# A change to a kernel

A Trainium2 kernel in Tile for eight cores. Each change is traced through the code before it is run; then its result is given, and at the end why.

## The inputs

From the reference program:

~~~python
kernel_name = 'mk_prb_d2_jaxref_r4_c83c49'
~~~

The reference program's inputs, by name, type and shape, before any split over the cores:

~~~text
L0_attn_x: bfloat16 [4, 2048, 256]
L0_attn_Wa: bfloat16 [256, 256]
L0_attn_Wx: bfloat16 [256, 256]
L0_attn_ba: bfloat16 [256]
L0_attn_bx: bfloat16 [256]
L0_attn_Lam: bfloat16 [256]
L0_ffn_Wq: bfloat16 [256, 1024]
L0_ffn_bq: bfloat16 [1024]
L0_ffn_Wk: bfloat16 [256, 1024]
L0_ffn_bk: bfloat16 [1024]
L0_ffn_Wv: bfloat16 [256, 1024]
L0_ffn_bv: bfloat16 [1024]
L0_ffn_Wr: bfloat16 [256, 16]
L0_ffn_br: bfloat16 [16]
L0_ffn_Wo: bfloat16 [256, 256]
L0_ffn_bo: bfloat16 [256]
L1_attn_W_q: bfloat16 [256, 256]
L1_attn_b_q: bfloat16 [256]
L1_attn_W_k: bfloat16 [256, 256]
L1_attn_b_k: bfloat16 [256]
L1_attn_W_v: bfloat16 [256, 256]
L1_attn_b_v: bfloat16 [256]
L1_attn_W_o: bfloat16 [256, 256]
L1_attn_b_o: bfloat16 [256]
L1_ffn_W_r: bfloat16 [256, 256]
L1_ffn_W_k: bfloat16 [256, 256]
L1_ffn_W_v: bfloat16 [256, 256]
L1_ffn_mu_r: bfloat16 [256]
L1_ffn_mu_k: bfloat16 [256]
~~~

## The kernel

This version passes the check below.

~~~python
import math
import numpy as np
from concourse import bass, mybir
from concourse.masks import make_identity
F32 = mybir.dt.float32
BF = mybir.dt.bfloat16
I32 = mybir.dt.int32
U32 = mybir.dt.uint32
AF = mybir.ActivationFunctionType
OP = mybir.AluOpType
ds = bass.ds
LN8 = math.log(8.0)
def input_shard_spec():
    return {
        "L0_attn_x": (("core_a", "core_b"), None, None),
        "L0_attn_Wa": (None, "hbm"),
        "L0_attn_Wx": (None, "hbm"),
        "L0_attn_ba": ("hbm",),
        "L0_attn_bx": ("hbm",),
        "L0_attn_Lam": ("hbm",),
    }
def kernel(tc, ins, outs):
    nc = tc.nc
    out = outs[0]
    ins = {k: v[tuple(slice(None) for _ in v.shape)] for k, v in ins.items()}
    V, S, G, PE = nc.vector, nc.scalar, nc.gpsimd, nc.tensor
    pid = nc.partition_id()
    par = pid % 2
    b2 = (pid // 2) * 2
    partner = b2 + (1 - par)
    mask_np = np.zeros((2, 128, 64), np.float32)
    jj_, cc_ = np.meshgrid(np.arange(64), np.arange(64), indexing="ij")
    for p_ in range(2):
        mask_np[p_, :64] = jj_ <= cc_
        mask_np[p_, 64:] = (jj_ <= cc_) if p_ == 1 else (jj_ < cc_)
    me_np = np.zeros((128, 2), np.float32)
    for e_ in range(2):
        me_np[:, e_] = np.where((np.arange(128) // 16) % 2 == e_, 0.25, 0.0)
    mask_d = nc.inline_tensor(mask_np)
    me_d = nc.inline_tensor(me_np)
    from contextlib import ExitStack
    with ExitStack() as es:
        cp = es.enter_context(tc.sbuf_pool(name="const", bufs=1))
        ap_ = es.enter_context(tc.sbuf_pool(name="act", bufs=1))
        wp = es.enter_context(tc.sbuf_pool(name="work", bufs=2))
        pp = es.enter_context(tc.psum_pool(name="ps", bufs=1))
        s_es = ExitStack()
        es.callback(s_es.close)
        s_pool = [s_es.enter_context(tc.psum_pool(name="psS0", bufs=3))]
        def psS():
            return s_pool[0].tile([128, 2, 512], F32, name="S", tag="S", bufs=3)
        def psS1():
            return s_pool[0].tile([128, 3, 512], F32, name="S1", tag="S1", bufs=2)
        def switch_spool():
            s_es.close()
            s_pool[0] = s_es.enter_context(tc.psum_pool(name="psS1", bufs=2, reuse_waits="tile"))
        def psA():
            return pp.tile([128, 512], F32, name="acc", tag="acc", bufs=1)
        def psM(shape=(128, 512), dt=F32):
            return pp.tile(list(shape), dt, name="m", tag="m", bufs=1)
        ET = mybir.EngineType
        ms = ExitStack()
        es.callback(ms.close)
        ms.enter_context(tc.manual_schedule(engines={ET.PE, ET.Activation, ET.DVE}))
        PB = 7
        identf = cp.tile([128, 128], F32, name="identf")
        make_identity(nc, identf[:])
        ident = cp.tile([128, 128], BF, name="ident")
        V.tensor_copy(ident[:], identf[:])
        epad = cp.tile([128, 384], BF, name="epad")
        G.memset(epad[:], 0.0)
        G.tensor_copy(epad[:, 128:256], identf[:])
        ones = cp.tile([128, 128], BF, name="ones")
        G.memset(ones[:], 1.0)
        onesf = cp.tile([128, 128], F32, name="onesf")
        G.memset(onesf[:], 1.0)
        quarter = cp.tile([128, 1], F32, name="quarter")
        G.memset(quarter[:], 0.25)
        wz = wp.tile([128, 512], BF, name="wz", tag="ts3", bufs=1)
        G.memset(wz[:], 0.0)
        warm = psS()
        for i in range(30):
            PE.matmul(warm[:, i % 2, :], lhsT=wz[:, 0:128], rhs=wz[:], start=True, stop=True)
        eps = cp.tile([128, 1], F32, name="eps")
        G.memset(eps[:], 1e-5)
        dum = cp.tile([128, 1], F32, name="dum")
        S.activation(dum[:], eps[:], AF.Sqrt)
        hl8 = cp.tile([128, 1], F32, name="hl8")
        G.memset(hl8[:], -0.5 * LN8)
        x_all = ap_.tile([128, 2, 8, 256], BF, name="x_all")
        xv = ins["L0_attn_x"].flatten().rearrange("(n p two c) -> p two n c", n=8, p=128, two=2, c=256)
        for n in range(0, 8, 2):
            nc.sync.dma_start(out=x_all[:, 0, n:n + 2, :], in_=xv[:, 0, n:n + 2, :])
            S.dma_start(out=x_all[:, 1, n:n + 2, :], in_=xv[:, 1, n:n + 2, :])
        def load(eng, name, shape, src, dt=BF):
            t = cp.tile(shape, dt, name="c_" + name)
            eng.dma_start(out=t[:], in_=src)
            return t
        k2 = lambda a: a.rearrange("(k p) n -> p k n", p=128)
        row = lambda a: a.rearrange("(o n) -> o n", o=1)
        col2 = lambda a: a.rearrange("(k p) -> p k", p=128)
        Wa = load(nc.sync, "Wa", [128, 2, 128], k2(ins["L0_attn_Wa"][:, :]))
        Wx = load(nc.sync, "Wx", [128, 2, 128], k2(ins["L0_attn_Wx"][:, :]))
        rgc = cp.tile([128, 3], BF, name="rgc")
        for i, n in enumerate(["L0_attn_ba", "L0_attn_bx", "L0_attn_Lam"]):
            nc.sync.dma_start(out=rgc[:, i:i + 1], in_=ins[n].rearrange("(p o) -> p o", o=1))
        Wr = load(nc.sync, "Wr", [128, 2, 16], k2(ins["L0_ffn_Wr"][:, :]))
        br = load(nc.sync, "br", [1, 16], row(ins["L0_ffn_br"]))
        Wqkv = ap_.tile([128, 3, 2, 1024], BF, name="Wqkv", tag="ev")
        Wq = Wqkv[:, 0]
        nc.sync.dma_start(out=Wq, in_=k2(ins["L0_ffn_Wq"][:, :]))
        Wk = Wqkv[:, 1]
        nc.sync.dma_start(out=Wk, in_=k2(ins["L0_ffn_Wk"][:, :]))
        Wv = Wqkv[:, 2]
        nc.sync.dma_start(out=Wv, in_=k2(ins["L0_ffn_Wv"][:, :]))
        b3 = ap_.tile([1, 3, 1024], BF, name="b3", tag="t6")
        for i, n in enumerate(["L0_ffn_bq", "L0_ffn_bk", "L0_ffn_bv"]):
            nc.sync.dma_start(out=b3[:, i, :], in_=row(ins[n]))
        Wo = load(nc.sync, "Wo", [128, 2, 256], k2(ins["L0_ffn_Wo"][:, :]))
        bo = load(nc.sync, "bo", [1, 256], row(ins["L0_ffn_bo"]))
        W1q = load(nc.sync, "W1q", [128, 2, 256], k2(ins["L1_attn_W_q"][:, :]))
        W1k = load(nc.sync, "W1k", [128, 2, 256], k2(ins["L1_attn_W_k"][:, :]))
        W1v = load(nc.sync, "W1v", [128, 2, 256], k2(ins["L1_attn_W_v"][:, :]))
        W1o = load(nc.sync, "W1o", [128, 2, 256], k2(ins["L1_attn_W_o"][:, :]))
        Fr = load(nc.sync, "Fr", [128, 2, 256], k2(ins["L1_ffn_W_r"][:, :]))
        Fk = load(nc.sync, "Fk", [128, 2, 256], k2(ins["L1_ffn_W_k"][:, :]))
        Fv = load(nc.sync, "Fv", [128, 2, 256], k2(ins["L1_ffn_W_v"][:, :]))
        c1b = cp.tile([128, 5, 2], BF, name="c1b")
        for i, n in enumerate(["L1_attn_b_q", "L1_attn_b_k", "L1_attn_b_v", "L1_ffn_mu_r", "L1_ffn_mu_k"]):
            nc.sync.dma_start(out=c1b[:, i, :], in_=col2(ins[n]))
        b1o = load(nc.sync, "b1o", [1, 256], row(ins["L1_attn_b_o"]))
        maskb = load(G, "maskb", [128, 64], mask_d[ds(par, 1), :, :].rearrange("o p c -> p (o c)"))
        me = load(G, "me", [128, 2], me_d[:, :], F32)
        def newton_rstd(var, n):
            v = wp.tile([128, n], F32, name="nr_v", tag="nr_v%d" % n)
            V.tensor_scalar(v[:], var, 1e-5, None, OP.add)
            ti = wp.tile([128, n], I32, name="nr_t", tag="nr_t%d" % n)
            V.tensor_scalar(ti[:], v[:].bitcast(I32), 1, None, OP.logical_shift_right)
            y = wp.tile([128, n], F32, name="nr_y", tag="nr_y%d" % n)
            V.tensor_scalar(y[:].bitcast(I32), ti[:], -1.0, 1597463007.0, OP.mult, OP.add)
            V.tensor_scalar(v[:], v[:], -0.5, None, OP.mult)
            a = wp.tile([128, n], F32, name="nr_a", tag="nr_a%d" % n)
            for _ in range(3):
                V.tensor_tensor(a[:], y[:], y[:], OP.mult)
                V.tensor_tensor(a[:], a[:], v[:], OP.mult)
                V.scalar_tensor_tensor(y[:], a[:], 1.5, y[:], OP.add, OP.mult)
            return y
        ab = cp.tile([128, 3], F32, name="ab")
        am = cp.tile([128, 1], F32, name="am")
        wrf = cp.tile([128, 2, 16], F32, name="wrf")
        G.tensor_copy(wrf[:], Wr[:])
        G.tensor_scalar(ab[:], rgc[:], 0.5, None, OP.mult)
        xnT = ap_.tile([128, 2, 2, 1024], BF, name="xnT", tag="t_xnT")
        xn = ap_.tile([128, 2, 8, 256], BF, name="xn", tag="t_xn")
        mv = cp.tile([128, 2, 8, 2], F32, name="mv")
        ssq = cp.tile([128, 5, 2], F32, name="ssq")
        junk = wp.tile([128, 256], BF, name="junk", tag="ts2")
        on_act = [(0, 1), (1, 1), (0, 3), (1, 3), (0, 5)]
        for a, (t, n) in enumerate(on_act):
            S.activation(junk[:], x_all[:, t, n, :], AF.Square, accum_out=ssq[:, a, 1:2])
            S.activation(junk[:], x_all[:, t, n, :], AF.Identity, accum_out=ssq[:, a, 0:1])
        for n in range(8):
            for t in range(2):
                if (t, n) not in on_act:
                    st = wp.tile([128, 6], F32, name="bn", tag="bn", bufs=4)
                    V.bn_stats(st[:], x_all[:, t, n, :])
                    V.bn_aggr(mv[:, t, n, :], st[:])
        V.tensor_scalar(ssq[:], ssq[:], 1.0 / 256, None, OP.mult)
        m2 = cp.tile([128, 5], F32, name="m2")
        V.tensor_tensor(m2[:], ssq[:, :, 0], ssq[:, :, 0], OP.mult)
        V.tensor_tensor(ssq[:, :, 1], ssq[:, :, 1], m2[:], OP.subtract)
        V.tensor_scalar(ssq[:, :, 1], ssq[:, :, 1], 0.0, None, OP.max)
        V.tensor_copy(mv[:, :, 1:5:2, :], ssq[:, 0:4, :].rearrange("p (n t) s -> p t n s", t=2))
        V.tensor_copy(mv[:, 0, 5, :], ssq[:, 4, :])
        sd = cp.tile([128, 16], F32, name="sd")
        S.activation(sd[:].rearrange("p (t n) -> p t n", t=2), mv[:, :, :, 1], AF.Sqrt, bias=eps[:])
        rs = cp.tile([128, 16], F32, name="rs")
        V.reciprocal(rs[:], sd[:])
        nmr = cp.tile([128, 16], F32, name="nmr")
        V.scalar_tensor_tensor(nmr[:].rearrange("p (t n) -> p t n", t=2), mv[:, :, :, 0], -1.0,
                               rs[:].rearrange("p (t n) -> p t n", t=2), OP.mult, OP.mult)
        xm_ps = psA()
        cnt = 0
        for t in range(2):
            for n0 in (0, 4):
                for n in range(n0, n0 + 4):
                    j = t * 8 + n
                    if n in (1, 4, 6):
                        S.activation(xn[:, t, n, :], x_all[:, t, n, :], AF.Identity, bias=nmr[:, j:j + 1],
                                     scale=rs[:, j:j + 1])
                    else:
                        V.tensor_scalar(xn[:, t, n, :], x_all[:, t, n, :], mv[:, t, n, 0:1], rs[:, j:j + 1],
                                        OP.subtract, OP.mult)
        S.activation(am[:], ab[:, 2:3], AF.Tanh)
        for t in range(2):
            for n0 in (0, 4):
                tp = s_pool[0].tile([128, 2, 4, 128], BF, name="tpS", tag="S", bufs=3)
                for n in range(4):
                    for k in range(2):
                        PE.transpose(tp[:, k, n, :], xn[:, t, n0 + n, k * 128:(k + 1) * 128], ident[:])
                        PE.matmul(xm_ps[:, k:k + 1], lhsT=xn[:, t, n0 + n, k * 128:(k + 1) * 128],
                                  rhs=ones[:, 0:1], start=(cnt == 0 and k == 0), stop=(cnt == 15),
                                  skip_group_check=True)
                    cnt += 1
                dst = xnT[:, :, t, n0 * 128:(n0 + 4) * 128].rearrange("p k (n c) -> p k n c", n=4)
                if n0 == 0:
                    S.copy(dst, tp[:])
                else:
                    V.tensor_copy(dst, tp[:])
        tha = ap_.tile([128, 2, 1024], F32, name="tha", tag="b8a")
        thu = ap_.tile([128, 2, 2, 1024], BF, name="thu", tag="b8d")
        sqbt = ap_.tile([128, 2, 2048], BF, name="sqbt", tag="b8e")
        thx, u = thu[:, 0], thu[:, 1]
        sq, bt = sqbt[:, 0, :], sqbt[:, 1, :]
        atat = ap_.tile([128, 2, 2048], F32, name="atat", tag="b16")
        at, at2 = atat[:, 0, :], atat[:, 1, :]
        def gate(W, o, bi, t):
            ps = psS()
            for h in range(2):
                for k in range(2):
                    PE.matmul(ps[:, h, :], lhsT=W[:, k, :], rhs=xnT[:, k, t, h * 512:(h + 1) * 512],
                              start=(k == 0), stop=(k == 1))
            S.activation(o[:, t, :], ps[:].rearrange("p a b -> p (a b)"), AF.Tanh, bias=ab[:, bi:bi + 1], scale=0.5)
        G.tensor_scalar(am[:], am[:], 0.5, 0.5, OP.mult, OP.add)
        G.tensor_scalar(am[:], am[:], 1.0, None, OP.min)
        xm = cp.tile([128, 2], F32, name="xm")
        V.tensor_copy(xm[:], xm_ps[:, 0:2])
        lg_ps = psM()
        for k in range(2):
            PE.matmul(lg_ps[0:1, 0:16], lhsT=xm[:, k:k + 1], rhs=wrf[:, k, :], start=(k == 0), stop=(k == 1))
        rt = cp.tile([1, 64], F32, name="rt")
        lg = rt[:, 0:16]
        V.scalar_tensor_tensor(lg, lg_ps[0:1, 0:16], 1.0 / 2048, br[:], OP.mult, OP.add)
        l8 = rt[:, 16:24]
        V.max(l8, lg)
        idx = cp.tile([1, 8], U32, name="idx")
        V.max_index(idx[:], l8, lg)
        V.tensor_scalar(rt[:, 24:25], l8[:, 0:1], -1.0, None, OP.mult)
        e16 = cp.tile([1, 16], F32, name="e16")
        S.activation(e16[:], lg, AF.Exp, bias=rt[:, 24:25], accum_out=rt[:, 25:26])
        S.activation(rt[:, 28:32], l8[:, 0:4], AF.Exp, bias=rt[:, 24:25])
        hs = [nc.values_load(idx[0:1, j:j + 1], min_val=0, max_val=15) for j in range(4)]
        Wqs = cp.tile([128, 2, 4, 64], BF, name="Wqs")
        Wks = cp.tile([128, 2, 4, 64], BF, name="Wks")
        Wvs = cp.tile([128, 2, 4, 64], BF, name="Wvs")
        bsr = cp.tile([1, 3, 4, 64], BF, name="bsr")
        for j in range(2):
            V.tensor_copy(Wqs[:, :, j, :], Wq[:, :, ds(hs[j] * 64, 64)])
            V.tensor_copy(Wks[:, :, j, :], Wk[:, :, ds(hs[j] * 64, 64)])
        for j in range(4):
            G.tensor_copy(bsr[:, :, j, :], b3[:, :, ds(hs[j] * 64, 64)])
        V.reciprocal(rt[:, 26:27], rt[:, 25:26])
        V.tensor_scalar(rt[:, 27:28], rt[:, 26:27], -1.0, None, OP.mult)
        S.activation(rt[:, 36:40], rt[:, 28:32], AF.Exp, scale=rt[:, 26:27], bias=rt[:, 27:28],
                     accum_out=rt[:, 33:34])
        S.activation(rt[:, 34:35], rt[:, 27:28], AF.Exp)
        V.scalar_tensor_tensor(rt[:, 35:36], rt[:, 34:35], 12.0, rt[:, 33:34], OP.mult, OP.add)
        V.reciprocal(rt[:, 32:33], rt[:, 35:36])
        g = rt[:, 40:44]
        V.tensor_scalar(g, rt[:, 36:40], rt[:, 32:33], None, OP.mult)
        gate(Wa, tha, 0, 0)
        gate(Wa, tha, 0, 1)
        gate(Wx, thx, 1, 0)
        for j in range(2, 4):
            V.tensor_copy(Wqs[:, :, j, :], Wq[:, :, ds(hs[j] * 64, 64)])
            V.tensor_copy(Wks[:, :, j, :], Wk[:, :, ds(hs[j] * 64, 64)])
        g_ps = psM()
        for i in range(3):
            for pr in range(2):
                PE.matmul(g_ps[:, 6 + i * 2 + pr:7 + i * 2 + pr],
                          lhsT=bsr[0:1, i, 2 * pr:2 * pr + 2, :].rearrange("p a b -> p (a b)"),
                          rhs=ones[0:1, 0:1], start=True, stop=True, skip_group_check=True)
        PE.matmul(g_ps[:, 0:4], lhsT=onesf[0:1, 0:128], rhs=g, start=True, stop=True, skip_group_check=True)
        PE.matmul(g_ps[0:64, 4:6], lhsT=onesf[0:1, 0:64], rhs=rt[:, 40:44:2], start=True, stop=True,
                  skip_group_check=True, tile_position=(0, 0))
        PE.matmul(g_ps[64:128, 4:6], lhsT=onesf[0:1, 0:64], rhs=rt[:, 41:44:2], start=True, stop=True,
                  skip_group_check=True, tile_position=(0, 64))
        gb = cp.tile([128, 12], F32, name="gb")
        V.tensor_copy(gb[:], g_ps[:, 0:12])
        gall = gb[:, 0:6]
        bsel = gb[:, 6:12].rearrange("p (a b) -> p a b", a=3)
        g2 = cp.tile([128, 2], F32, name="g2")
        V.scalar_tensor_tensor(g2[:], gall[:, 4:6], 0.125, gall[:, 4:6], OP.mult, OP.mult)
        for j in range(4):
            V.tensor_scalar(Wvs[:, :, j, :], Wv[:, :, ds(hs[j] * 64, 64)], gall[:, j:j + 1], None, OP.mult)
        QT = ap_.tile([128, 2, 1024], BF, name="QT")
        KT = ap_.tile([128, 2, 2048], BF, name="KT")
        V0 = ap_.tile([128, 16, 256], BF, name="V0")
        def projQ(pr, hlist=(0, 1)):
            for h in hlist:
                ps = psM()
                for k in range(2):
                    PE.matmul(ps[:], lhsT=Wqs[:, k, 2 * pr:2 * pr + 2, :].rearrange("p a b -> p (a b)"),
                              rhs=xnT[:, k, ds(par, 1), h * 512:(h + 1) * 512], start=(k == 0), stop=(k == 1))
                V.tensor_scalar(QT[:, pr, h * 512:(h + 1) * 512], ps[:], bsel[:, 0, pr:pr + 1], g2[:, pr:pr + 1],
                                OP.add, OP.mult)
        def projK(pr, q, ps=None):
            ps = psM() if ps is None else ps
            for k in range(2):
                PE.matmul(ps[:], lhsT=Wks[:, k, 2 * pr:2 * pr + 2, :].rearrange("p a b -> p (a b)"),
                          rhs=xnT[:, k, q // 2, (q % 2) * 512:(q % 2 + 1) * 512], start=(k == 0), stop=(k == 1))
            V.tensor_scalar(KT[:, pr, q * 512:(q + 1) * 512], ps[:], bsel[:, 1, pr:pr + 1], None, OP.add)
        def projV(kt0):
            ps = psM((128, 2, 256))
            for q in range(2):
                kt = kt0 + q
                for k in range(2):
                    PE.matmul(ps[:, q, :], lhsT=xnT[:, k, kt // 8, (kt % 8) * 128:(kt % 8 + 1) * 128],
                              rhs=Wvs[:, k, :, :].rearrange("p a b -> p (a b)"), start=(k == 0), stop=(k == 1))
            V.tensor_copy(V0[:, kt0:kt0 + 2, :], ps[:])
        at_tv = at.rearrange("p (i two) -> p two i", two=2)
        u_tv = u.rearrange("p t i -> p (t i)").rearrange("p (i two) -> p two i", two=2)
        def wide(kind, a, t):
            ps = psS()
            if kind == "V":
                pv = ps[:].rearrange("p a (b c) -> p (a b) c", b=2)
                for q in range(4):
                    kt = a + q
                    for k in range(2):
                        PE.matmul(pv[:, q, :], lhsT=xnT[:, k, kt // 8, (kt % 8) * 128:(kt % 8 + 1) * 128],
                                  rhs=Wvs[:, k, :, :].rearrange("p a b -> p (a b)"), start=(k == 0), stop=(k == 1))
                V.tensor_copy(V0[:, a:a + 4, :], pv)
                return
            for h in range(2):
                for k in range(2):
                    PE.matmul(ps[:, h, :], lhsT=Wks[:, k, 2 * a:2 * a + 2, :].rearrange("p a b -> p (a b)"),
                              rhs=xnT[:, k, t, h * 512:(h + 1) * 512], start=(k == 0), stop=(k == 1))
            V.tensor_scalar(KT[:, a, t * 1024:(t + 1) * 1024], ps[:].rearrange("p a b -> p (a b)"),
                            bsel[:, 1, a:a + 1], None, OP.add)
        projQ(0, (0,))
        wide("K", 0, 0)
        gate(Wx, thx, 1, 1)
        S.activation(tha[:], tha[:], AF.Exp, bias=hl8[:], scale=-0.5 * LN8)
        wide("V", 0, 0)
        wide("K", 0, 1)
        for kt in (4, 8, 12):
            wide("V", kt, 0)
        V.tensor_scalar(at_tv, tha[:], 1.0, am[:], OP.min, OP.mult)
        for t in range(2):
            G.tensor_scalar(thx[:, t, :], thx[:, t, :], 1.0, None, OP.add)
            G.tensor_tensor(u_tv[:, t, :], thx[:, t, :], xnT[:, ds(par, 1), t, :].rearrange("p o i -> p (o i)"),
                            OP.mult)
        G.tensor_tensor(at2, at, at, OP.mult)
        yt = ap_.tile([128, 2048], BF, name="yt", tag="t6")
        yown = ap_.tile([128, 1024], BF, name="yown")
        yrec = ap_.tile([128, 1024], BF, name="yrec")
        ytv = yt[:].rearrange("p (i two) -> p two i", two=2)
        RG = [list(range(8))]
        def bcast(ev, mine, rep):
            with tc.collective(replica_groups=RG, shared_outs=[ev], sems=1) as cc:
                (recv,) = cc.sems
                cc.remote_dma_broadcast_einops(ev, mine, remote_sem=recv, repeat=rep)
                cc.wait_inc(recv, 16, acquire=[ev])
        def rg_sqrt():
            S.activation(sq, at2, AF.Sqrt, bias=quarter[:], scale=-0.25)
        def rg_bt(t):
            sl = slice(t * 1024, (t + 1) * 1024)
            V.tensor_tensor(bt[:, sl], sq[:, sl], u.rearrange("p t i -> p (t i)")[:, sl], OP.mult)
        def rg_scan(q):
            sl = slice(q * 512, (q + 1) * 512)
            V.tensor_tensor_scan(yt[:, sl], at[:, sl], bt[:, sl], 0.0 if q == 0 else yt[:, q * 512 - 1:q * 512],
                                 OP.mult, OP.add)
        def rg_send():
            ysend = ap_.tile([128, 1024], BF, name="ysend", tag="b8a")
            V.tensor_copy(ysend[:], ytv[:, ds(1 - par, 1), :].rearrange("p o i -> p (o i)"))
            G.tensor_copy(yown[:], ytv[:, ds(par, 1), :].rearrange("p o i -> p (o i)"))
            yev = ap_.tile([128, 8, 1024], BF, name="yev", tag="ev", bufs=1)
            bcast(yev[:], ysend[:], "R p f -> S p R f")
            G.tensor_copy(yrec[:], yev[:, ds(partner, 1), :].rearrange("p o i -> p (o i)"))
        bvg = cp.tile([128, 2], BF, name="bvg")
        crow = cp.tile([1, 256], BF, name="crow")
        c1 = cp.tile([128, 5, 2], F32, name="c1")
        crow1 = cp.tile([1, 256], BF, name="crow1")
        FT = [cp.tile([128, 2, 256], BF, name="FT%d" % i) for i in range(3)]
        WrT, WkT, WvT = FT
        def prep_rows():
            V.tensor_tensor(bvg[:], bsel[:, 2, :], gall[:, 4:6], OP.mult)
            G.tensor_copy(c1[:], c1b[:])
            ps = psM()
            for pr in range(2):
                PE.matmul(ps[0:1, 0:256], lhsT=bvg[:, pr:pr + 1], rhs=Wo[:, pr, :], start=(pr == 0),
                          stop=(pr == 1), skip_group_check=True)
            for k in range(2):
                PE.matmul(ps[0:1, 256:512], lhsT=c1b[:, 2, k:k + 1], rhs=W1o[:, k, :], start=(k == 0),
                          stop=(k == 1), skip_group_check=True)
            V.tensor_tensor(crow[:], ps[0:1, 0:256], bo[:], OP.add)
            V.tensor_tensor(crow1[:], ps[0:1, 256:512], b1o[:], OP.add)
        def prep_w(wi):
            W, WT = (Fr, Fk, Fv)[wi], FT[wi]
            tp = psM((128, 2, 2, 128), BF)
            for dblk in range(2):
                for cblk in range(2):
                    PE.transpose(tp[:, cblk, dblk, :], W[:, dblk, cblk * 128:(cblk + 1) * 128], ident[:])
            V.tensor_scalar(WT[:].rearrange("p k (d c) -> p k d c", d=2), tp[:], 0.5 if wi == 2 else 1.0, None,
                            OP.mult)
        rexp = []
        for e in range(2):
            r_ = cp.tile([128, 4, 4, 32], BF, name="rexp%d" % e)
            G.memset(r_[:], 0.0)
            rexp.append(r_)
        L = {}
        def alloc_l1():
            L["x1"] = ap_.tile([128, 8, 256], F32, name="x1", tag="b8d")
            L["xn1T"] = ap_.tile([128, 2, 16, 2, 64], BF, name="xn1T", tag="t_xnT")
            L["ppad"] = ap_.tile([128, 2, 1025], BF, name="ppad", tag="b8e")
            G.memset(L["ppad"][:, :, 0:1], 0.0)
            L["K1T"] = ap_.tile([128, 2, 2048], BF, name="K1T", tag="t_xn")
            L["Q1T"] = ap_.tile([128, 2, 2, 1024], BF, name="Q1T", tag="b8a")
            L["V1"] = ap_.tile([128, 16, 8, 64], BF, name="V1", tag="b16")
            G.memset(L["V1"][:], 0.0)
            G.memset(L["V1"][:, :, :, 16:17], 1.0)
            G.memset(L["V1"][:, :, :, 32:33], 1.0)
        hi, lo, lo1, lo2 = [], [], [], []
        clock = [0.0, 0.0]
        def bg(lst, delay, fn, tag=None):
            lst.append((delay, fn, tag))
        last = {}
        phase = [0]
        queues = (("hi", hi), ("lo", lo), ("lo1", lo1), ("lo2", lo2))
        def pop(nm, q):
            _, fn, _ = q.pop(0)
            last[nm] = clock[0]
            fn()
        def run_bg(n):
            for _ in range(n):
                for nm, q in queues[:3 + phase[0]]:
                    if q and clock[0] >= last.get(nm, -1e9) + q[0][0]:
                        pop(nm, q)
                        break
        def require(tag):
            for nm, q in queues:
                while any(t[2] == tag for t in q):
                    pop(nm, q)
        def flush(q):
            while q:
                q.pop(0)[1]()
        OnTs = {}
        def units0(c, pr):
            st = {}
            if pr == 0:
                OnTs[c] = wp.tile([128, 2, 512], BF, name="OnT", tag="OnT")
            OnT = OnTs[c]
            def mk(kt):
                def emS():
                    s = psS()
                    for hh in range(2):
                        PE.matmul(s[:, hh, :], lhsT=KT[64 * hh:64 * hh + 64, pr, kt * 128:(kt + 1) * 128],
                                  rhs=QT[64 * hh:64 * hh + 64, pr, c * 512:(c + 1) * 512], start=True, stop=True,
                                  tile_position=(64 * hh, 0))
                    return s
                def emE(s):
                    P = wp.tile([128, 3, 512], BF, name="P", tag="P", bufs=PB)
                    S.activation(P[:, 0:2, :], s[:], AF.Exp)
                    cur, lev = P[:, 0:2, :], 0
                    stack = st.setdefault("stk", [])
                    while stack and stack[-1][0] == lev:
                        _, o = stack.pop()
                        a = wp.tile([128, 2, 512], BF, name="ts%d" % lev, tag="ts%d" % lev, bufs=2 if lev < 3 else 1)
                        (G if lev == 0 and (kt // 2) % 2 == 1 and kt < 15 else V).tensor_tensor(a[:], o, cur, OP.add)
                        cur, lev = a[:], lev + 1
                    stack.append((lev, cur))
                    return P
                def emPV(P):
                    if kt == 0:
                        st["O"] = psA()
                    O = st["O"]
                    for hh in range(2):
                        j = 2 * pr + hh
                        PE.matmul(O[64 * hh:64 * hh + 64, :], lhsT=V0[:, kt, j * 64:(j + 1) * 64], rhs=P[:, hh, :],
                                  start=(kt == 0), stop=(kt == 15), skip_group_check=True,
                                  tile_position=(0, 64 * hh))
                    if kt == 12:
                        require(("q10", "q2", "prep", "none")[2 * c + pr])
                    if kt == 15:
                        O_sb = wp.tile([128, 512], F32, name="O_sb", tag="O_sb")
                        V.tensor_copy(O_sb[:], O[:])
                        T = st["stk"][0][1]
                        rx = wp.tile([128, 8, 64], BF, name="rx", tag="rx")
                        def n1():
                            nat = psM()
                            for qt in range(4):
                                for hh in range(2):
                                    PE.matmul(nat[:, qt * 2 + hh:qt * 2 + hh + 1],
                                              lhsT=T[:, hh, qt * 128:(qt + 1) * 128], rhs=ones[:, 0:1], start=True,
                                              stop=True, skip_group_check=True)
                            rn = wp.tile([128, 8], F32, name="rn", tag="rn")
                            V.reciprocal(rn[:], nat[:, 0:8])
                            G.tensor_copy(rx[:], rn[:, :, None].broadcast_to([128, 8, 64]))
                        def n2():
                            R = psM()
                            for qt in range(4):
                                PE.matmul(R[:, qt * 128:(qt + 1) * 128],
                                          lhsT=rx[:, 2 * qt:2 * qt + 2, :].rearrange("p a b -> p (a b)"),
                                          rhs=ident[:], start=True, stop=True, skip_group_check=True)
                            V.tensor_tensor(OnT[:, pr, :], O_sb[:], R[:], OP.mult)
                            if pr == 1:
                                last["lo"] = clock[0]
                                last["lo1"] = clock[0] + 18000
                                last["lo2"] = clock[0] + 20000
                                post0(c, OnT)
                                ffn(c)
                        bg(hi, 0, n1)
                        bg(hi, 1800, n2)
                return emS, emE, emPV, 904
            return [mk(kt) for kt in range(16)]
        own = {}
        def post0(c, OnT):
            q = lo
            vv = wp.tile([128, 4], F32, name="vv1", tag="vv1")
            mv1 = wp.tile([128, 4, 2], F32, name="mv1", tag="mv1")
            own[c] = wp.tile([128, 2, 512], BF, name="xown", tag="xown")
            def pX(n):
                if c == 0 and n == 0:
                    alloc_l1()
                x1 = L["x1"]
                i = 4 * c + n
                X = psM()
                tk = slice(n * 128, (n + 1) * 128)
                for pr in range(2):
                    PE.matmul(X[:, 0:256], lhsT=OnT[:, pr, tk], rhs=Wo[:, pr, :], start=(pr == 0), stop=False)
                PE.matmul(X[:, 0:256], lhsT=ones[0:1, 0:128], rhs=crow[:], start=False, stop=False)
                PE.matmul(X[:, 0:256], lhsT=yown[:, i * 128:(i + 1) * 128],
                          rhs=epad[:, ds(128 - 128 * par, 256)], start=False, stop=False)
                PE.matmul(X[:, 0:256], lhsT=yrec[:, i * 128:(i + 1) * 128],
                          rhs=epad[:, ds(128 * par, 256)], start=False, stop=True)
                V.tensor_tensor(x1[:, i, :], X[:, 0:256],
                                x_all[:, ds(par, 1), i, :].rearrange("p o c -> p (o c)"), OP.add)
                st = wp.tile([128, 6], F32, name="bn", tag="bn", bufs=4)
                V.bn_stats(st[:], x1[:, i, :])
                V.bn_aggr(mv1[:, n, :], st[:])
            def pT():
                V.tensor_copy(vv[:], mv1[:, :, 1])
                rs = newton_rstd(vv[:], 4)
                tp = psM((128, 2, 4, 128), BF)
                for n in range(4):
                    i = 4 * c + n
                    xo = wp.tile([128, 256], BF, name="xo", tag="xo", bufs=4)
                    V.tensor_scalar(xo[:], L["x1"][:, i, :], mv1[:, n, 0:1], rs[:, n:n + 1], OP.subtract, OP.mult)
                    xos.append(xo)
            def pT2():
                tp = psM((128, 2, 4, 128), BF)
                for n in range(4):
                    for k in range(2):
                        PE.transpose(tp[:, k, n, :], xos[n][:, k * 128:(k + 1) * 128], ident[:])
                V.tensor_copy(own[c][:].rearrange("p k (n c) -> p k n c", n=4), tp[:])
                ev = ap_.tile([128, 8, 1024], BF, name="xev", tag="ev", bufs=1)
                bcast(ev[:], own[c][:].rearrange("p k i -> p (k i)"), "R p f -> S p R f")
                evv = ev[:].rearrange("p r (k kt j) -> p r k kt j", k=2, kt=8)
                for k in range(2):
                    for t in range(2):
                        G.tensor_copy(L["xn1T"][:, k, 8 * c:8 * c + 8, t, :],
                                      evv[:, ds(b2 + t, 1), k, :, :].rearrange("p o kt j -> p (o kt) j"))
                G.tensor_copy(L["ppad"][:, :, 1 + 512 * c:513 + 512 * c],
                              ev[:, ds(partner, 1), :].rearrange("p o (k i) -> p (o k) i", k=2))
            def pQ(m):
                ps = psM()
                for k in range(2):
                    PE.matmul(ps[:], lhsT=W1q[:, k, m * 128:(m + 1) * 128], rhs=own[c][:, k, :], start=(k == 0),
                              stop=(k == 1))
                for e in range(2):
                    V.tensor_scalar(L["Q1T"][:, m, e, c * 512:(c + 1) * 512], ps[:], c1[:, 0, m:m + 1],
                                    me[:, e:e + 1], OP.add, OP.mult)
            def pK(m, h):
                ps = psM()
                r0 = 8 * c + 4 * h
                for k in range(2):
                    PE.matmul(ps[:], lhsT=W1k[:, k, m * 128:(m + 1) * 128],
                              rhs=L["xn1T"][:, k, r0:r0 + 4, :, :].rearrange("p a b j -> p (a b j)"),
                              start=(k == 0), stop=(k == 1))
                V.tensor_scalar(L["K1T"][:, m, r0 * 128:(r0 + 4) * 128], ps[:], c1[:, 1, m:m + 1], None, OP.add)
            def pV(kt0, m):
                ps = psM((128, 4, 128))
                for q_ in range(4):
                    for k in range(2):
                        PE.matmul(ps[:, q_, :],
                                  lhsT=L["xn1T"][:, k, kt0 + q_, :, :].rearrange("p b j -> p (b j)"),
                                  rhs=W1v[:, k, m * 128:(m + 1) * 128], start=(k == 0), stop=(k == 1))
                psv = ps[:].rearrange("p q (j e d) -> p q j e d", j=4, e=2)
                for e in range(2):
                    V.tensor_copy(L["V1"][:, kt0:kt0 + 4, 4 * m:4 * m + 4, 48 * e:48 * e + 16], psv[:, :, :, e, :])
            xos = []
            for n in range(4):
                bg(lo, 1500 if n == 0 else 0, lambda n=n: pX(n), (c, 0))
            bg(lo, 0, pT, (c, 0))
            bg(lo, 2700, pT2, (c, 0))
            for m in range(2):
                q = (lo, lo1)[m]
                bg(q, 900, lambda m=m: pQ(m), (c, m))
                for h in range(2):
                    bg(q, (7200, 0)[m] if h == 0 else 0, lambda m=m, h=h: pK(m, h), (c, m))
                for h in range(2):
                    bg(q, 0, lambda m=m, h=h: pV(8 * c + 4 * h, m), (c, m))
        def ffn(c):
            F = {}
            def f0():
                for nm, tg_ in (("xp", "ts0"), ("df", "ts0"), ("xr", "ts1"), ("xk", "ts1"), ("kk", "ts2")):
                    F[nm] = wp.tile([128, 2, 512], BF, name=nm, tag=tg_, bufs=2)
                xp, df, xr, xk = F["xp"], F["df"], F["xr"], F["xk"]
                V.tensor_copy(xp[:], L["ppad"][:, :, ds(512 * c + par, 512)])
                V.tensor_tensor(df[:], own[c][:], xp[:], OP.subtract)
                for k in range(2):
                    V.scalar_tensor_tensor(xk[:, k, :], df[:, k, :], c1[:, 4, k:k + 1], xp[:, k, :], OP.mult, OP.add)
                    V.scalar_tensor_tensor(xr[:, k, :], df[:, k, :], c1[:, 3, k:k + 1], xp[:, k, :], OP.mult, OP.add)
            def fk(d):
                xk, kk = F["xk"], F["kk"]
                ps = psM()
                for k in range(2):
                    PE.matmul(ps[:], lhsT=WkT[:, k, d * 128:(d + 1) * 128], rhs=xk[:, k, :], start=(k == 0),
                              stop=(k == 1))
                V.tensor_scalar(kk[:, d, :], ps[:], 0.0, None, OP.max)
                V.tensor_tensor(kk[:, d, :], kk[:, d, :], kk[:, d, :], OP.mult)
            ths = {}
            def fr(n):
                rp = psM((128, 2, 256))
                for q_ in range(2):
                    tk = slice((n + q_) * 128, (n + q_ + 1) * 128)
                    for k in range(2):
                        PE.matmul(rp[:, q_, :], lhsT=F["xr"][:, k, tk], rhs=WrT[:, k, :], start=(k == 0), stop=(k == 1))
                ths[n] = rp
            def fr2(n):
                th = wp.tile([128, 2, 256], BF, name="th", tag="th", bufs=1)
                S.activation(th[:], ths[n][:], AF.Tanh, scale=0.5)
                ths[n] = th
            def fv(n):
                vp = psM((128, 2, 256))
                for q_ in range(2):
                    tk = slice((n + q_) * 128, (n + q_ + 1) * 128)
                    for k in range(2):
                        PE.matmul(vp[:, q_, :], lhsT=F["kk"][:, k, tk], rhs=WvT[:, k, :], start=(k == 0), stop=(k == 1))
                f = wp.tile([128, 2, 256], F32, name="f", tag="f", bufs=1)
                V.scalar_tensor_tensor(f[:], ths[n][:], 1.0, vp[:], OP.add, OP.mult)
                i = 4 * c + n
                G.tensor_tensor(L["x1"][:, i:i + 2, :], L["x1"][:, i:i + 2, :], f[:], OP.add)
            q = lo2
            tg = ("f", c)
            bg(q, 0, f0, tg)
            bg(q, 4000, lambda: fk(0), tg)
            bg(q, 1200, lambda: fk(1), tg)
            for n in (0, 2):
                bg(q, 1200, lambda n=n: fr(n), tg)
                bg(q, 700, lambda n=n: fr2(n), tg)
                bg(q, 700, lambda n=n: fv(n), tg)
        CH = [(0, 512), (512, 384), (896, 128)]
        Ons = {}
        def units1(ci, m, e):
            q0c, wc = CH[ci]
            gi = 2 * m + e
            K1T, Q1T, V1 = L["K1T"], L["Q1T"], L["V1"]
            if gi == 0:
                Ons[ci] = wp.tile([128, 4, 512], BF, name="On", tag="On", bufs=1)
            On = Ons[ci]
            spans = [(kt, max(0, 64 * kt - q0c)) for kt in range((q0c + wc) // 64)]
            nfull = q0c // 64
            full, dg = spans[:nfull + 1], spans[nfull + 1:]
            if wc == 512:
                order = full + [dg[i] for p in (6, 5, 4) for i in (p, 6 - p)] + [dg[3]]
            else:
                order = full + dg
            rows, cur, o = [], [], 0
            for kt, a in order:
                while a < wc:
                    w = min(wc - a, 512 - o)
                    cur.append((kt, a, o, w))
                    o += w
                    a += w
                    if o == 512:
                        rows.append(cur)
                        cur, o = [], 0
            if cur:
                rows.append(cur)
            banks = [(j, b) for b in rows for j in range(4)]
            tot = lambda b: b[1][-1][2] + b[1][-1][3]
            fulls = [b for b in banks if tot(b) == 512]
            part = [b for b in banks if tot(b) < 512]
            groups = [fulls[3 * i:3 * i + 3] for i in range(len(fulls) // 3)]
            rest = fulls[3 * (len(fulls) // 3):]
            if rest:
                groups.append(rest + ([part.pop(0)] if part else []))
            while part:
                groups.append(part[:3])
                part = part[3:]
            npv = sum(len(b[1]) for gr in groups for b in gr)
            st = {"n": 0}
            seen = set()
            def mk(ui, gr):
                def view(t):
                    ws = [tot(b) for b in gr]
                    if all(w == ws[0] for w in ws):
                        return t[:, 0:len(gr), 0:ws[0]]
                    return t[:].rearrange("p a b -> p (a b)")[:, 0:sum(ws)]
                def emS():
                    if ui == 0:
                        require((min(ci, 1), m))
                    s = psS1()
                    mx = max(len(b[1]) for b in gr)
                    for si in range(mx):
                        for bi, (j, sp) in enumerate(gr):
                            if si < len(sp):
                                kt, a, o, w = sp[si]
                                PE.matmul(s[:, bi, o:o + w],
                                          lhsT=K1T[32 * j:32 * j + 32, m, kt * 128:(kt + 1) * 128],
                                          rhs=Q1T[32 * j:32 * j + 32, m, e, q0c + a:q0c + a + w],
                                          start=True, stop=True, skip_group_check=True, tile_position=(32 * j, 0))
                    return s
                def emE(s):
                    P = wp.tile([128, 3, 512], BF, name="P", tag="P", bufs=PB)
                    S.activation(view(P), view(s), AF.Exp)
                    bi = 0
                    while bi < len(gr):
                        sp = gr[bi][1]
                        be = bi
                        while be < len(gr) and gr[be][1] == sp:
                            be += 1
                        for kt, a, o, w in sp:
                            d0 = 64 * kt - q0c
                            if d0 < 0 or a >= d0 + 64:
                                continue
                            mo = a - d0
                            mw = min(64 - mo, w)
                            v = P[:, bi:be, o:o + mw]
                            V.tensor_tensor(v, v, maskb[:, None, mo:mo + mw].broadcast_to([128, be - bi, mw]),
                                            OP.mult)
                        bi = be
                    return P
                def emPV(P):
                    if ui == 0:
                        st["O"] = psA()
                    O = st["O"]
                    mx = max(len(b[1]) for b in gr)
                    for si in range(mx):
                        for bi, (j, sp) in enumerate(gr):
                            if si < len(sp):
                                kt, a, o, w = sp[si]
                                st["n"] += 1
                                PE.matmul(O[32 * j:32 * j + 32, a:a + w],
                                          lhsT=V1[:, kt, 4 * m + j, 32 * e:32 * e + 32], rhs=P[:, bi, o:o + w],
                                          start=(j not in seen), stop=(st["n"] > npv - 4), skip_group_check=True,
                                          tile_position=(0, 32 * j))
                                seen.add(j)
                    if ui == len(groups) - 1:
                        norm1(ci, m, e, O, On)
                cols = sum(tot(b) for b in gr)
                return emS, emE, emPV, cols * 0.833 + 51
            return [mk(ui, gr) for ui, gr in enumerate(groups)]
        def norm1(ci, m, e, O, On):
            q0c, wc = CH[ci]
            nq = wc // 128
            gi = 2 * m + e
            O_sb = wp.tile([128, 512], F32, name="O_sb", tag="O_sb")
            V.tensor_copy(O_sb[:, 0:wc], O[:, 0:wc])
            x1 = L["x1"]
            def n1():
                nat = psM()
                for qt in range(nq):
                    PE.matmul(nat[:, qt * 4:qt * 4 + 4], lhsT=O_sb[:, qt * 128:(qt + 1) * 128],
                              rhs=identf[:, 16 * (1 - e):128:32], start=True, stop=True, skip_group_check=True)
                rn = wp.tile([128, 4, 4], F32, name="rn1", tag="rn1")
                V.reciprocal(rn[:, 0:nq, :], nat[:, 0:4 * nq].rearrange("p (a b) -> p a b", b=4))
                V.tensor_copy(rexp[e][:, 0:nq, :, 16 * e:16 * e + 16],
                              rn[:, 0:nq, :, None].broadcast_to([128, nq, 4, 16]))
            def n2():
                R = psM()
                for qt in range(nq):
                    PE.matmul(R[:, qt * 128:(qt + 1) * 128],
                              lhsT=rexp[e][:, qt, :, :].rearrange("p a b -> p (a b)"), rhs=ident[:],
                              start=True, stop=True, skip_group_check=True)
                V.tensor_tensor(On[:, gi, 0:wc], O_sb[:, 0:wc], R[:, 0:wc], OP.mult)
            def pj(n):
                if n == 0:
                    require(("f", min(ci, 1)))
                gs = range(3) if gi == 2 else (3,)
                X = psM()
                tk = slice(n * 128, (n + 1) * 128)
                for a, g_ in enumerate(gs):
                    PE.matmul(X[:, 0:256], lhsT=On[:, g_, tk], rhs=W1o[:, g_ // 2, :], start=(a == 0),
                              stop=(gi == 3))
                if gi == 2:
                    PE.matmul(X[:, 0:256], lhsT=ones[0:1, 0:128], rhs=crow1[:], start=False, stop=True)
                i = q0c // 128 + n
                if gi == 2:
                    V.tensor_tensor(x1[:, i, :], X[:, 0:256], x1[:, i, :], OP.add)
                else:
                    ob = wp.tile([128, 256], BF, name="ob", tag="ob", bufs=3)
                    V.tensor_tensor(ob[:], X[:, 0:256], x1[:, i, :], OP.add)
                    ev = ap_.tile([128, 8, 256], BF, name="oev", tag="oev", bufs=2)
                    bcast(ev[:], ob[:], "R p f -> S p R f")
                    nc.sync.dma_start(out=ov[i], in_=ev[:].rearrange("p (b t) f -> p b (t f)", b=4))
            bg(hi, 1200, n1)
            bg(hi, 1200, n2)
            if gi >= 2:
                for n in range(nq):
                    bg(hi, 1200 if n == 0 else 0, lambda n=n: pj(n))
        ov = out[:, :, :].flatten().rearrange("(b i p f) -> i p b f", b=4, i=8, p=128, f=512)
        ms.close()
        ms.enter_context(tc.manual_schedule(engines={ET.PE, ET.Activation}))
        bg(lo, 0, lambda: projQ(1, (0,)), "q10")
        for q_ in range(4):
            bg(lo, 0, lambda q_=q_: projK(1, q_), "q10")
        bg(lo, 0, lambda: projQ(0, (1,)), "q2")
        bg(lo, 0, lambda: projQ(1, (1,)), "q2")
        bg(lo, 0, prep_rows, "prep")
        for wi in range(3):
            bg(lo, 0, lambda wi=wi: prep_w(wi), "prep")
        bg(hi, 4500, rg_sqrt, "rg")
        for t in range(2):
            bg(hi, 1800, lambda t=t: rg_bt(t), "rg")
        for q_ in range(4):
            bg(hi, 1000, lambda q_=q_: rg_scan(q_), "rg")
        bg(hi, 0, rg_send, "rg")
        last["hi"] = 0.0
        U0 = []
        for c in range(2):
            for pr in range(2):
                U0 += units0(c, pr)
        Ss, Pq = {}, {}
        n0 = len(U0)
        for i in range(3):
            Ss[i] = U0[i][0]()
        U1 = []
        S1 = {}
        for p in range(n0 // 2):
            for i in (2 * p, 2 * p + 1):
                Pq[i] = U0[i][1](Ss.pop(i))
                clock[0] += U0[i][3]
            for i in (2 * p + 3, 2 * p + 4):
                if i < n0:
                    Ss[i] = U0[i][0]()
            if 2 * p + 2 == n0:
                switch_spool()
                phase[0] = 1
                for m in range(2):
                    for e in range(2):
                        U1 += units1(0, m, e)
                for i in range(2):
                    S1[i] = U1[i][0]()
            run_bg(1)
            for i in (2 * p, 2 * p + 1):
                U0[i][2](Pq.pop(i))
            run_bg(1)
        i = 0
        nch = 1
        while i < len(U1):
            Pc = U1[i][1](S1.pop(i))
            clock[0] += U1[i][3]
            if i + 2 >= len(U1) and nch < len(CH):
                for m in range(2):
                    for e in range(2):
                        U1 += units1(nch, m, e)
                nch += 1
            if i + 2 < len(U1):
                S1[i + 2] = U1[i + 2][0]()
            run_bg(1)
            U1[i][2](Pc)
            run_bg(1)
            i += 1
        while hi or lo:
            assert not lo and not lo2
            flush(hi)
~~~

## The check

Each version is built for the chip and then run in the instruction-level simulator with its race detector on. The run must end, and the outputs must be finite and agree with the reference within bounds. A version can fail by a data race, a semaphore race, a deadlock, NaN or inf, wrong values, a read of memory that it has not written, or a refusal by the build. The simulator fills memory that was never written with NaN and refuses most reads of bytes that still belong to an earlier tile. Tile gives a tile its slot at its first write; tiles of one tag take their slots in the order in which the code first writes them, while other ready work may be reordered; a deadlock over slots is found when the kernel is built.

## Change 1, to the kernel above

~~~diff
--- before.py
+++ after.py
@@ -63,6 +63,11 @@
         es.callback(ms.close)
         ms.enter_context(tc.manual_schedule(engines={ET.PE, ET.Activation, ET.DVE}))
         PB = 7
+        x_all = ap_.tile([128, 2, 8, 256], BF, name="x_all")
+        xv = ins["L0_attn_x"].flatten().rearrange("(n p two c) -> p two n c", n=8, p=128, two=2, c=256)
+        for a, b in ((0, 2), (2, 4), (4, 8)):
+            nc.sync.dma_start(out=x_all[:, 0, a:b, :], in_=xv[:, 0, a:b, :])
+            S.dma_start(out=x_all[:, 1, a:b, :], in_=xv[:, 1, a:b, :])
         identf = cp.tile([128, 128], F32, name="identf")
         make_identity(nc, identf[:])
         ident = cp.tile([128, 128], BF, name="ident")
@@ -79,7 +84,7 @@
         wz = wp.tile([128, 512], BF, name="wz", tag="ts3", bufs=1)
         G.memset(wz[:], 0.0)
         warm = psS()
-        for i in range(30):
+        for i in range(28):
             PE.matmul(warm[:, i % 2, :], lhsT=wz[:, 0:128], rhs=wz[:], start=True, stop=True)
         eps = cp.tile([128, 1], F32, name="eps")
         G.memset(eps[:], 1e-5)
@@ -87,11 +92,6 @@
         S.activation(dum[:], eps[:], AF.Sqrt)
         hl8 = cp.tile([128, 1], F32, name="hl8")
         G.memset(hl8[:], -0.5 * LN8)
-        x_all = ap_.tile([128, 2, 8, 256], BF, name="x_all")
-        xv = ins["L0_attn_x"].flatten().rearrange("(n p two c) -> p two n c", n=8, p=128, two=2, c=256)
-        for n in range(0, 8, 2):
-            nc.sync.dma_start(out=x_all[:, 0, n:n + 2, :], in_=xv[:, 0, n:n + 2, :])
-            S.dma_start(out=x_all[:, 1, n:n + 2, :], in_=xv[:, 1, n:n + 2, :])
         def load(eng, name, shape, src, dt=BF):
             t = cp.tile(shape, dt, name="c_" + name)
             eng.dma_start(out=t[:], in_=src)
@@ -332,15 +332,15 @@
         gate(Wx, thx, 1, 1)
         S.activation(tha[:], tha[:], AF.Exp, bias=hl8[:], scale=-0.5 * LN8)
         wide("V", 0, 0)
+        V.tensor_scalar(at_tv, tha[:], 1.0, am[:], OP.min, OP.mult)
         wide("K", 0, 1)
         for kt in (4, 8, 12):
             wide("V", kt, 0)
-        V.tensor_scalar(at_tv, tha[:], 1.0, am[:], OP.min, OP.mult)
+        G.tensor_tensor(at2, at, at, OP.mult)
         for t in range(2):
             G.tensor_scalar(thx[:, t, :], thx[:, t, :], 1.0, None, OP.add)
             G.tensor_tensor(u_tv[:, t, :], thx[:, t, :], xnT[:, ds(par, 1), t, :].rearrange("p o i -> p (o i)"),
                             OP.mult)
-        G.tensor_tensor(at2, at, at, OP.mult)
         yt = ap_.tile([128, 2048], BF, name="yt", tag="t6")
         yown = ap_.tile([128, 1024], BF, name="yown")
         yrec = ap_.tile([128, 1024], BF, name="yrec")
@@ -412,11 +412,15 @@
             G.memset(L["V1"][:, :, :, 32:33], 1.0)
         hi, lo, lo1, lo2 = [], [], [], []
         clock = [0.0, 0.0]
-        def bg(lst, delay, fn, tag=None):
-            lst.append((delay, fn, tag))
         last = {}
         phase = [0]
         queues = (("hi", hi), ("lo", lo), ("lo1", lo1), ("lo2", lo2))
+        def bg(lst, delay, fn, tag=None):
+            if not lst:
+                for nm, q in queues:
+                    if q is lst:
+                        last[nm] = max(last.get(nm, -1e9), clock[0])
+            lst.append((delay, fn, tag))
         def pop(nm, q):
             _, fn, _ = q.pop(0)
             last[nm] = clock[0]
@@ -435,6 +439,10 @@
             while q:
                 q.pop(0)[1]()
         OnTs = {}
+        pend = []
+        def drain(k):
+            while len(pend) > k:
+                pend.pop(0)()
         def units0(c, pr):
             st = {}
             if pr == 0:
@@ -451,6 +459,9 @@
                 def emE(s):
                     P = wp.tile([128, 3, 512], BF, name="P", tag="P", bufs=PB)
                     S.activation(P[:, 0:2, :], s[:], AF.Exp)
+                    pend.append(lambda: tree(P))
+                    return P
+                def tree(P):
                     cur, lev = P[:, 0:2, :], 0
                     stack = st.setdefault("stk", [])
                     while stack and stack[-1][0] == lev:
@@ -459,7 +470,6 @@
                         (G if lev == 0 and (kt // 2) % 2 == 1 and kt < 15 else V).tensor_tensor(a[:], o, cur, OP.add)
                         cur, lev = a[:], lev + 1
                     stack.append((lev, cur))
-                    return P
                 def emPV(P):
                     if kt == 0:
                         st["O"] = psA()
@@ -474,9 +484,11 @@
                     if kt == 15:
                         O_sb = wp.tile([128, 512], F32, name="O_sb", tag="O_sb")
                         V.tensor_copy(O_sb[:], O[:])
-                        T = st["stk"][0][1]
                         rx = wp.tile([128, 8, 64], BF, name="rx", tag="rx")
                         def n1():
+                            while pend and len(st["stk"]) > 1 or st["stk"][0][0] < 4:
+                                pend.pop(0)()
+                            T = st["stk"][0][1]
                             nat = psM()
                             for qt in range(4):
                                 for hh in range(2):
@@ -499,7 +511,7 @@
                                 last["lo2"] = clock[0] + 20000
                                 post0(c, OnT)
                                 ffn(c)
-                        bg(hi, 0, n1)
+                        bg(hi, 4400, n1)
                         bg(hi, 1800, n2)
                 return emS, emE, emPV, 904
             return [mk(kt) for kt in range(16)]
@@ -801,7 +813,7 @@
         bg(lo, 0, prep_rows, "prep")
         for wi in range(3):
             bg(lo, 0, lambda wi=wi: prep_w(wi), "prep")
-        bg(hi, 4500, rg_sqrt, "rg")
+        bg(hi, 6500, rg_sqrt, "rg")
         for t in range(2):
             bg(hi, 1800, lambda t=t: rg_bt(t), "rg")
         for q_ in range(4):
@@ -834,9 +846,11 @@
                 for i in range(2):
                     S1[i] = U1[i][0]()
             run_bg(1)
+            drain(3)
             for i in (2 * p, 2 * p + 1):
                 U0[i][2](Pq.pop(i))
             run_bg(1)
+            drain(2 if 2 * p + 2 < n0 else 0)
         i = 0
         nch = 1
         while i < len(U1):
~~~

### Trace

1. Hunks in order.
   - `x_all` and its loads move to the top, with slices (0,2), (2,4), (4,8) instead of four pairs.
   - The warm-up matmuls drop from 30 to 28.
   - `at_tv` moves before `wide("K", 0, 1)`, and `at2` moves before the `thx`/`u_tv` loop (tags b8a, b16, b8d).
   - `bg` now refreshes `last` when its list is empty.
   - `pend`/`drain` are new. `emE` defers the adder tree (tags P, ts0 to ts3).
   - `n1` fetches `T` late, and its delay goes from 0 to 4400.
   - `rg_sqrt` goes from 4500 to 6500.
   - The unit loop calls `drain(3)`, then `drain(2)`, or `drain(0)` on the last trip.

2. Loads: the slices cover n = 0..7 for both halves, the tile is written whole before `bn_stats`, and `xv` keeps its name and shape. Nothing between the old and new places uses either. Warm-up: 28 trips still write both halves of `warm`, which no one reads.

3. `at_tv` reads `tha` after its Exp, and `am` after two G ops, both emitted earlier. DVE is still manually ordered there, so could it stall forever ahead of `wide("K", 0, 1)`? The Exp needs only `gate` results, whose matmuls precede it on PE. The S slots PE wants next are freed by `gate(Wx, thx, 1, 1)` and by the earlier V copies. No cycle forms. `at2` reads `at` after that write; `u_tv` reads `thx`, a different tile. The first reader of `at2` is `rg_sqrt`, emitted much later.

4. Is the deferred tree given the right P? `pend.append(lambda: tree(P))` closes over the local P of each `emE` call, and `kt` and `st` belong to `mk` and the unit. Trip 0 leaves trees 0 and 1 pending. Trip 1 pends 2 and 3, `drain(3)` runs 0 and `drain(2)` runs 1. In general trees 2p-2 and 2p-1 run in trip p. P(2p) is read last there by trip p+1, when P(2p+3) is the newest, so four tiles are live against `PB = 7`. P(i+7) is never first written before tree i is emitted. Add order is unchanged, so the values are too.

5. Does `n1` find a finished tree, and is ts3 (one slot) safe? Each trip adds 1808 to the clock.
   - The rg items fire at trips 3, 4, 5, 6, 7, 8 and 9, with `rg_send` in the second slot of 9 (18080).
   - `n1` of unit 0 is due at 22480, so it fires at trip 12, and its `n2` at trip 13 (25312).
   - Unit 0's ts3 is written at trip 8, unit 1's at trip 16.
   - Unit 1: queued at trip 15 (28928), `n1` at trip 18, `n2` at trip 19 (36152 against 36160).
   - Unit 2: ts3 at trip 24, `n1` at 26, `n2` at 27.
   - Unit 3: ts3 at trip 31, by `drain(0)`.

   Every `T` is read before the next ts3 write, and the `while` in `n1` finds `stk[0][0]` equal to 4, so it never pops an empty list.

6. `ffn` shares ts0, ts1 and ts2. If `f0` ran in trip 31 before the pending trees, `xr` and `xk` would hold both ts1 slots while tree 63 needs one. `n1` on PE would then stand ahead of the `fk` and `fr` matmuls that free them, which would be a deadlock. Does it happen?
   - `post0(0)` runs at trip 19: lo from 36160, lo1 from 54160, lo2 from 56160.
   - lo: pX at trips 20 and 21, pT at 22, pT2 at 24, pQ at 25, pK twice at 29, pV twice at 30. lo is then empty.
   - Trip 31 has clock 57856, `phase` 1, and `f0` is eligible. lo1 comes earlier in `queues`: pQ(1) was due at 55060 and takes the first `run_bg`; pK with delay 0 takes the second.

   `drain(0)` then emits all trees, and `f0` fires only at i = 1 of the second loop.

7. Second phase, with t relative to 57856. A full group adds 1330.5; chunk 0 has 7 groups per head set, chunk 1 has 12.
   - `n1` of unit 3 fires at i = 3 (5322), `n2` at i = 5 (7343), which queues `post0(1)`.
   - lo: pX0 at i = 7, pX1 at 8, pX2 and pX3 at 9, pT at 10, pT2 at 13 (16068 against 16056), pQ at 14, pK at 21 and 22, pV twice at 25.
   - Chunk 1's first `emS` is issued at i = 26 with `require((1, 0))`, and that part is complete. lo1 runs at i = 26 to 28, before chunk 1's m = 1.

   So K1T, Q1T and V1 are written before they are read.

8. `psM` has one slot, and `fr` holds it until `fr2`. Can another task fall between them?
   - ffn(0): `pj(0)` at i = 23 pops the rest in one run through `require(("f", 0))`; nothing intervenes.
   - ffn(1): `f0` at i = 29, fk at 33 and 34, fr(0) at 35, fr2 at 36, fv at 37, fr(2) at 39 (47462).
   - `norm1` is queued at i = 39, so its `n1` (due 48662) fires first at i = 40 (48792), and fr2 follows in the second `run_bg`.

   PE therefore stops at `nat` until fr2's Tanh. ACT reaches that Tanh after Exp(40) only, and S(40) was emitted at i = 38, ahead of `nat`. The `th` slot was freed by fv(0). There is no cycle; `n2` and fv follow at i = 41.

9. Other reuse: `O_sb` has two slots. Unit 2 writes at trip 23 after `n2` of unit 0 at 13; unit 3 writes at 31 after `n2` of unit 1 at 19; gi 0 writes at i = 6 after `n2` of unit 2. Tags b8a, b8d, b8e and b16 are retaken at trip 20, after `rg_send` at trip 9. The q10 items are popped by trip 2, before S(16) in trip 6; q2 is popped by trip 3, before S(32) in trip 14. `lo` and `lo2` are empty by then, so the final assertion holds.

10. Weighing: the riskiest new access is tree 63's ts1 write against `f0`. It is closed by lo1 preceding lo2 in `queues[:3+phase[0]]` in trip 31, together with `drain(2 if 2 * p + 2 < n0 else 0)`. Second is `nat` between fr(2) and fr2, closed by the two-group lead of S. The forecast is that the version should pass, with the remaining risk in slot timing.

Verdict before the run: it passes the check (chance of passing: 82 in 100).

### Result

The version passed the check.

## Why change 1 passed

A near version deadlocked:

~~~text
concourse.bass_interp.DeadlockException: Deadlock detected!
Tile df_1531 (needed by I-1536, InstTensorTensor from kernel.py::612) is waiting for a slot of tag 'ts0' of pool 'work' (bufs=2); all of that tag's slots are held by ts0_1471, xp_1530.
If the tiles on a line above must be live at the same time, raise bufs= for their tag or give some of them another tag.
Core 0, ins I-1537, InstTensorScalarPtr from kernel.py::614 deadlocked waiting for instruction I-1536, InstTensorTensor from kernel.py::612 to complete in instruction I-1537
[cut]
~~~

From that version to this one:

~~~diff
--- before.py
+++ after.py
@@ -851,5 +851,5 @@
                 U0[i][2](Pq.pop(i))
             run_bg(1)
-            drain(2)
+            drain(2 if 2 * p + 2 < n0 else 0)
         i = 0
         nch = 1
~~~

The tightest place is where the last adder tree meets `f0`. With kt = 15, tree 63 adds the last pair in a fresh ts0 tile, then adds it to the ts0 tile holding kt 12+13. That older tile stays live until tree 63 runs. `f0` puts both `xp` and `df` on ts0, which has two slots. It fires in the second loop at i = 1, while unit 3's `n1`, which would empty `pend`, fires only at i = 3.

In this version `drain(2 if 2 * p + 2 < n0 else 0)` empties `pend` in trip 31, so all of tree 63's ts0 writes and reads precede `f0`.

With `drain(2)`, trees 62 and 63 stay pending. The message names ts0_1471 and xp_1530 as holders and df_1531 as waiter. ts0_1471 is likely tree 61's sum. Its only reader, tree 63, is emitted after `f0`, and that tree's own ts0 tile queues behind `df`. `xp` is read by `df`'s subtraction and the operations after it, so neither slot frees. The deciding rule is the stated one that tiles of a tag are first written in code order. The code supplies the order and the message confirms the blocked tag.

On a chip. No chip run of this version is shown, and a pass in the simulator leaves that open.

The trace in hindsight. The forecast was right, and step 6 decided it, dating `f0` at i = 1 and crediting `drain(0)`; recounting confirms that date. Its mechanism is false: "`xr` and `xk` would hold both ts1 slots". The kt 8 to 11 sum already holds one ts1 slot, so only one of the two could be written. Step 10 repeats the tag, "tree 63's ts1 write against `f0`"; the near run blocks earlier, on ts0, at `df`. Step 9 misdates b8a: `ysend` retakes it in `rg_send` at trip 9, and `Q1T` is first written by `pQ` at trip 25, not at trip 20; the reuse still comes after its earlier readers. The clock counts in steps 5, 7 and 8 recompute as given. The pass settles step 8's doubt about `nat` between `fr` and `fr2`, and step 3's about `at_tv`, in the simulator.

To carry over. When work is deferred into a pending list, check what the unfinished part still holds and has yet to write in each shared tag, and confirm that the tag has slots enough for that and the later tiles together, or that the list is emptied before any later code first writes tiles of that tag.
